# A change to a kernel

A Trainium2 kernel in raw Bass. Each change is traced through the code before it is run; then its result is given, and at the end why.

## The inputs

From the reference program:

~~~python
kernel_name = 'mk_seq_postln_d2_jaxref_r8_15b184'
~~~

The reference program's inputs, by name, type and shape:

~~~text
L0_attn_x: float32 [4, 1024, 128]
L0_attn_Wqkv: float32 [384, 128]
L0_attn_Wout: float32 [128, 128]
L0_ffn_Wg: float32 [8, 128]
L0_ffn_W1: float32 [8, 256, 128]
L0_ffn_W2: float32 [8, 256, 128]
L0_ffn_W3: float32 [8, 128, 256]
L1_attn_w_qkv: float32 [384, 128]
L1_attn_w_out: float32 [128, 128]
L1_attn_b_out: float32 [128]
L1_ffn_rW1: float32 [128, 256]
L1_ffn_rb1: float32 [256]
L1_ffn_rW2: float32 [256, 4]
L1_ffn_rb2: float32 [4]
L1_ffn_We1: float32 [4, 128, 512]
L1_ffn_be1: float32 [4, 512]
L1_ffn_We2: float32 [4, 512, 128]
L1_ffn_be2: float32 [4, 128]
~~~

## The kernel

This version passes the check below. Parts that the changes do not touch are left out, as marked.

~~~python
from contextlib import ExitStack
import numpy as np
import concourse.bass as bass
from concourse import mybir
ALU = mybir.AluOpType
ACT = mybir.ActivationFunctionType
AXX = mybir.AxisListType.X
F32 = mybir.dt.float32
F32R = mybir.dt.float32r
U32 = mybir.dt.uint32
P = 128
B, T, D, H = 4, 1024, 128, 16
DK = D // H
NTOK = B * T
CH = 512
TPC = CH // P
CPB = T // CH
KT = T // P
NT = NTOK // P
HG = 4
G = H // HG
NG = B * G
SLOT = 32
E0, F0 = 8, 256
E1, F1 = 4, 512
NH = E0 * F0 // P
assert NH == E1 * F1 // P
SCALE = float(DK) ** -0.5
CLIP = 10.0
EPS = 1e-5
NS = 2
NP = 4
AHEAD = 2
CP = 6
PAIRS = KT * HG
PAIRS_STEP = 2
SB = 3
HB = 4
LATE = (0, 2)
ROWS = 2 * SLOT
SUMS = H * CH // P
class Causal:
    HEADS = (0, 2, 1, 3)
    LEAD = 4
    SAVE_PREV, SAVE_0 = 1, 5
    def __init__(self, sem):
        self.n = 0
        pieces = []
        for qc in range(CPB):
            d = qc * TPC
            for kt in range(d):
                pieces += [("full", [(qc, kt, j, 0, CH)]) for j in self.HEADS]
            pieces += [("first", [(qc, d, j, 0, CH)]) for j in self.HEADS]
            pieces += [("edges", [(qc, d + 3, j, 0, P), (qc, d + 1, j, P, 3 * P)]) for j in self.HEADS]
            pieces += [("twins", [(qc, d + 2, j, 0, 2 * P), (qc, d + 2, j + 1, 2 * P, 2 * P)]) for j in (0, 2)]
        self.slots = [pieces[k:k + 3] for k in range(0, len(pieces), 3)]
        self.N = len(self.slots)
        assert len(pieces) == 3 * self.N and self.N % 2 == 0 and self.N % CP == 0
        self.last_kt = [qc * TPC + 2 for qc in range(CPB)]
        self.where, ends = {}, {}
        for n, slot in enumerate(self.slots):
            for bk, (_, parts) in enumerate(slot):
                for qc, kt, j, off, w in parts:
                    self.where[qc, kt, j] = n, bk, off, CH - w, w
                    ends[qc, kt] = n
        last = {(qc, kt): (kt == self.last_kt[qc], kt) for qc, kt in ends}
        self.blocks_at = [sorted((b for b in ends if ends[b] == n), key=lambda b: (b[0], last[b]))
                          for n in range(self.N)]
        self.V = len(ends)
        self.first_chunk = sum(b[0] == 0 for b in ends)
        self.clips = []
        for slot in self.slots:
            runs = []
            for bk, (kind, _) in enumerate(slot):
                if runs and runs[-1][0] == kind:
                    runs[-1][2] += 1
                else:
                    runs.append([kind, bk, 1])
            self.clips.append(runs)
        self.loads = 3 * HG
        self.stacks_loaded = [sem(f"l0_stacks_loaded{p}") for p in range(2)]
        self.zeroed = sem("l0_zeroed")
        self.v_staged = sem("l0_v_staged")
        self.scores_ready = sem("l0_scores_ready")
        self.exp_done = sem("l0_exp_done")
        self.clip_done = sem("l0_clip_done")
        self.pv_done = sem("l0_pv_done")
        self.o_saved = sem("l0_o_saved")
        self.o_kept = [sem(f"l0_o_kept{h}") for h in range(CPB)]
    def order_of(self, n):
        out = []
        for k in range(2):
            for bk, (_, parts) in enumerate(self.slots[n]):
                for qc, kt, j, off, w in parts[k:k + 1]:
                    out.append((bk, j, kt, (qc + 1) * CH - w, w, off))
        return out
    def read_by(self, n):
        k = n if n >= 0 else n + self.N
        return sum(len(b) for b in self.blocks_at[:k + 2]) - (0 if n >= 0 else self.V)
    def values_before(self, i):
        return self.V * i
class Full:
    HEADS = (0, 2, 1, 3)
    TURN_0, TURN_1 = 10, 2
    FIRST = PAIRS - 2 * PAIRS_STEP
    BESIDE_BACK = {6: (0, 1), 7: (2, 3), 8: (4, 5)}
    def __init__(self, sem):
        self.n = 1
        self.steps = [(qc, kt, qc * CH, CH, kt == KT - 1) for qc in range(CPB) for kt in range(KT)]
        self.S = len(self.steps)
        assert self.S % NP == 0 and self.S * PAIRS_STEP == PAIRS
        self.last = [s for s, x in enumerate(self.steps) if x[4]]
        self.E = HG * self.S
        self.gap = HG * (self.last[0] + 1)
        self.zeroed = sem("l1_zeroed")
        self.loads = 1 + HG
        self.stacks_loaded = [sem(f"l1_stacks_loaded{p}") for p in range(2)]
        self.v_staged = sem("l1_v_staged")
        self.ring_ready = sem("l1_ring_ready")
        self.ring_free = sem("l1_ring_free")
        self.half_ready = [sem(f"l1_half_ready{h}") for h in range(CPB)]
        self.halves_cut = [sem(f"l1_halves_cut{h}") for h in range(CPB)]
        self.upper_cut = sem("l1_upper_cut")
        self.negmax_ready = [sem(f"l1_negmax_ready{h}") for h in range(CPB)]
        self.aug_kept = [sem(f"l1_aug_kept{h}") for h in range(CPB)]
        self.aug_loaded = [[sem(f"l1_aug_loaded{p}{h}") for h in range(CPB)] for p in range(2)]
        self.scores_ready = sem("l1_scores_ready")
        self.exp_done = sem("l1_exp_done")
        self.pv_done = sem("l1_pv_done")
        self.o_saved = sem("l1_o_saved")
        self.o_kept = [sem(f"l1_o_kept{h}") for h in range(CPB)]
    def values_before(self, i):
        return NP + self.S * i
    def ring_base(self, i):
        return PAIRS * i + self.FIRST
    def ring_slot(self, k):
        return (self.FIRST + k) % 2
    def score_bank(self, e):
        return (e + (e >= self.gap)) % SB
    def score_room(self, e):
        n = e + (e >= self.gap)
        skipped = sum(g in (n - 2, n - 1) for g in (-1, self.gap))
        return e - 2 + skipped
    def pairs_at(self, s, nxt):
        first = PAIRS_STEP * (s - 2)
        if first < 0:
            return [(0, first + k + PAIRS) for k in range(PAIRS_STEP)]
        return [(1, first + k) for k in range(PAIRS_STEP)] if nxt else []
class Chain:
    def __init__(self, eng, sem):
        self.eng, self.sem, self.base, self.n = eng, sem, 0, 0
    def at(self, base):
        self.base, self.n = base, 0
    def link(self, ins, apart=None):
        self.n += 1
        ins.then_inc(self.sem, 1)
        self.eng.wait_ge(self.sem, self.base + self.n)
        if apart is not None:
            self.eng.sem_inc(apart, 1)
def build_program(nc, d, out):
    with ExitStack() as ctx:
        def sb(name, shape, dt=F32):
            return ctx.enter_context(nc.sbuf_tensor(name, shape, dt))
        def sem(name):
            return ctx.enter_context(nc.semaphore(name))
        with ExitStack() as overlay:
            bank = [overlay.enter_context(nc.psum_tensor(f"bank{i}", [P, CH], F32)) for i in range(4)]
            pair = [overlay.enter_context(nc.psum_tensor(f"hid_pair{i}", [P, 2, CH], F32)) for i in range(2)]
            hbank = [pair[0][:, 0, :], pair[0][:, 1, :], pair[1][:, 0, :], pair[1][:, 1, :]]
        with ExitStack() as overlay:
            causal_o = [overlay.enter_context(nc.psum_tensor(f"causal_o{h}", [P, CH], F32)) for h in range(CPB)]
            triple = [overlay.enter_context(nc.psum_tensor(f"triple{i}", [P, 3, CH], F32)) for i in range(2)]
        with ExitStack() as overlay:
            sbank = [overlay.enter_context(nc.psum_tensor(f"score{i}", [P, CH], F32)) for i in range(SB)]
            full_o = overlay.enter_context(nc.psum_tensor("full_o", [P, CH], F32))
            ring = [overlay.enter_context(nc.psum_tensor(f"max_pair{i}", [P, 2, CH], F32)) for i in range(2)]
        ident = sb("ident", [P, P])
        bound = sb("bound", [P, 2, P])
        expert_row = sb("expert_row", [2 * E0, E0, P], F32R)
        iota8 = sb("iota8", [P, E0])
        w_qkv0 = sb("w_qkv0", [P, 3, P])
        w_qkv1 = sb("w_qkv1", [P, 5, P])
        w_o = [sb(f"w_o{n}", [P, D]) for n in range(2)]
        b_o1 = sb("b_o1", [P, D])
        wg = sb("wg", [P, E0])
        w3 = sb("w3", [P, NH, P])
        rw1 = sb("rw1", [P, F0])
        rb1 = sb("rb1", [P, 2])
        rw2 = sb("rw2", [P, 2, E1])
        rb2 = sb("rb2", [P, E1])
        be1 = sb("be1", [P, NH])
        be2 = sb("be2", [P, E1])
        x_tm = sb("x_tm", [P, NT, D])
        v_all = sb("v_all", [P, NT, D])
        o_sb = [sb(f"o_sb{h}", [P, CH]) for h in range(CPB)]
        o_raw = sb("o_raw", [P, CH])
        o_rcp = sb("o_rcp", [P, CH])
        s_raw = sb("s_raw", [P, SUMS])
        s_rcp = sb("s_rcp", [P, SUMS])
        w_raw = [sb(f"w_raw{k}", [P, NH * P]) for k in range(2)]
        xt = [sb(f"xt{i}", [P, CH]) for i in range(2)]
        xt2 = xt[1]
        qk_hi = [sb(f"qk_hi{i}", [P, CH]) for i in range(4)]
        qk_lo = [sb(f"qk_lo{i}", [P, CH]) for i in range(4)]
        with ExitStack() as overlay:
            rh = overlay.enter_context(nc.sbuf_tensor("rh", [P, 2, CH], F32))
            hid_lo = [overlay.enter_context(nc.sbuf_tensor(f"hid_lo{i}", [P, CH], F32R)) for i in range(HB)]
            y_tmp = overlay.enter_context(nc.sbuf_tensor("y_tmp", [P, CH], F32))
        rope_a = sb("rope_a", [P, T])
        rope_b = sb("rope_b", [P, T])
        rot = [sb(f"rot{i}", [P, CH]) for i in range(4)]
        st6 = sb("st6", [P, 2, TPC, 6])
        mv = sb("mv", [P, 2, TPC, 2])
        rstd = sb("rstd", [P, 2, TPC])
        mhalf = sb("mhalf", [P, TPC])
        sc8 = sb("sc8", [P, TPC, 8])
        mx8 = sb("mx8", [P, TPC, 8])
        ix8 = sb("ix8", [P, TPC, 8], U32)
        ixf = sb("ixf", [P, TPC, 8])
        lead = sb("lead", [P, TPC])
        e_sm = sb("e_sm", [P, TPC, E1])
        p12 = sb("p12", [P, 2, TPC])
        gts = sb("gts", [P, 2, TPC, 8])
        g_halves = sb("g_halves", [P, TPC, 2 * E0])
        with ExitStack() as overlay:
            def osb(name, shape, dt=F32):
                return overlay.enter_context(nc.sbuf_tensor(name, shape, dt))
            k_st = [osb(f"k_st{p}", [P, HG, T], F32R) for p in range(2)]
            q_st = [osb(f"q_st{p}", [P, T], F32R) for p in range(2)]
            pad_rows = osb("pad_rows", [HG * H, T])
            v_st = [osb(f"v_st{p}", [P, KT, HG, SLOT]) for p in range(2)]
            negmax_h = osb("negmax_h", [P, CPB, 2, HG, TPC])
            negmax = osb("negmax", [P, CPB, HG, TPC])
            negmax2 = osb("negmax2", [P, CPB, 2, HG * TPC])
            negmax_t = osb("negmax_t", [P, CPB, SLOT])
            with ExitStack() as layer_only:
                cprobs = [layer_only.enter_context(nc.sbuf_tensor(f"cprobs{k}", [P, 3, CH], F32)) for k in range(CP)]
            with ExitStack() as layer_only:
                probs = [layer_only.enter_context(nc.sbuf_tensor(f"probs{k}", [P, HG, CH], F32)) for k in range(NP)]
        with ExitStack() as overlay:
# ... lines 241 to 248 left out
            with ExitStack() as layer_only:
                hid_hi = [layer_only.enter_context(nc.sbuf_tensor(f"hid_hi{i}", [P, CH], F32R)) for i in range(HB)]
# ... lines 251 to 254 left out
            with ExitStack() as layer_only:
                gate_rows = layer_only.enter_context(nc.sbuf_tensor("gate_rows", [E0, CH], F32))
# ... lines 257 to 261 left out
        q_scr0 = nc.dram_tensor("q_scr0", [B, P, 2, T], F32, kind="Internal").ap()
        k_scr0 = nc.dram_tensor("k_scr0", [B, H, 2, DK, T], F32, kind="Internal").ap()
        q_scr1 = nc.dram_tensor("q_scr1", [B, H, SLOT, T], F32, kind="Internal").ap()
        k_scr1 = nc.dram_tensor("k_scr1", [B, H, 3 * DK + 2, T], F32, kind="Internal").ap()
        o_scr = [nc.dram_tensor(f"o_scr{n}", [B, G, P, T], F32, kind="Internal").ap() for n in range(2)]
        rcp_scr = [nc.dram_tensor(f"rcp_scr{n}", [2, P, SUMS], F32, kind="Internal").ap() for n in range(2)]
        gate_scr = nc.dram_tensor("gate_scr", [2, E0, CH], F32, kind="Internal").ap()
        aug_scr = nc.dram_tensor("aug_scr", [2, CPB, P, SLOT], F32, kind="Internal").ap()
# ... lines 270 to 278 left out
        FILLS = 1
# ... lines 280 to 285 left out
        X_GROUPS = [(0,), (1,), (2, 3), (4, 5, 6, 7)]
        x_group = [k for k, cs in enumerate(X_GROUPS) for c in cs]
        class Stage:
            def __init__(self, n):
# ... lines 290 to 298 left out
                if n == 0:
                    self.x_in = [sem(f"st0_x_in{k}") for k in range(len(X_GROUPS))]
                    self.pair_stored = [sem(f"st0_pair_stored{p}") for p in range(2)]
                    return
                self.norm = sem(f"st{n}_norm")
                self.o_loaded = sem(f"st{n}_o_loaded")
# ... lines 305 to 352 left out
        FIRST = [(ident, "ident"), (w_qkv0, "w_qkv0")]
        CONSTS = [(bound, "bound"), (iota8, "iota8"), (w_o[0], "w_o0"), (w_o[1], "w_o1"), (expert_raw, "expert_row")]
        WEIGHTS = [(w_qkv1, "w_qkv1"), (wg, "wg"), (w3, "w3"), (rw1, "rw1"), (rb1, "rb1"), (rw2, "rw2"),
                   (be1, "be1"), (be2, "be2")]
        ALL_CONSTS = 16 * len(CONSTS)
        ALL_W = 16 * (len(WEIGHTS) + 2)
        x_tiles = d["x"].rearrange("(t p) c -> p t c", p=P)
        out_tiles = out.rearrange("(t p) c -> p t c", p=P)
        def bg(i):
            return i // G, i % G
        def rows_of(j):
            r = ROWS * (j * SLOT // ROWS)
            return r, slice(r, r + ROWS)
        def pe_slot_scores(pe, L, i, p, n):
            if n == 0:
                pe.wait_ge(L.stacks_loaded[p], 16 * L.loads * (i // 2 + 1))
            if not isinstance(i, int) or i > 0 or n >= 2:
                pe.wait_ge(L.exp_done, L.N * i + n - 1)
            for bk, j, kt, q0, w, off in L.order_of(n):
                r, rows = rows_of(j)
                last = nc.tensor.matmul(triple[n % 2][:, bk, off:off + w], k_st[p][rows, j, kt * P:(kt + 1) * P],
                                        q_st[p][rows, q0:q0 + w], start=True, stop=True, tile_position=(r, 0))
            last.then_inc(L.scores_ready, 1)
        def pe_slot_values(pe, L, i, p, n):
            for k, (qc, kt) in enumerate(L.blocks_at[n]):
                if k == 0:
                    pe.wait_ge(L.clip_done, L.N * i + n + 1)
                if kt == 0:
                    if qc == 0:
                        pe.wait_ge(L.v_staged, i + 1)
                    if not isinstance(i, int) or i > 0:
                        pe.wait_ge(L.o_saved, CPB * (i - 1) + qc + 1)
                for j in range(HG):
                    at, bk, off, c0, w = L.where[qc, kt, j]
                    last = nc.tensor.matmul(causal_o[qc][SLOT * j:SLOT * (j + 1), c0:c0 + w], v_st[p][:, kt, j, :],
                                            cprobs[at % CP][:, bk, off:off + w], start=(kt == 0),
                                            stop=(kt == L.last_kt[qc]), tile_position=(0, SLOT * j))
                last.then_inc(L.pv_done, 1)
        def pe_round(pe, L, i, p, nxt):
            for n in range(L.N):
                to = n + L.LEAD
                if to < L.N:
                    pe_slot_scores(pe, L, i, p, to)
                elif nxt:
                    pe_slot_scores(pe, L, i + 1, 1 - p, to - L.N)
                pe_slot_values(pe, L, i, p, n)
        def pe_causal(pe, L):
            for n in range(L.LEAD):
                pe_slot_scores(pe, L, 0, 0, n)
            pe_round(pe, L, 0, 0, True)
            with pe.Fori(0, NG // 2 - 1) as u:
                pe_round(pe, L, 2 * u + 1, 1, True)
                pe_round(pe, L, 2 * u + 2, 0, True)
            pe_round(pe, L, NG - 1, 1, False)
        def act_slot(act, L, i, n):
            if not isinstance(i, int) or i > 0 or n >= CP:
                act.wait_ge(L.pv_done, L.V * i + L.read_by(n - CP))
            act.wait_ge(L.scores_ready, L.N * i + n + 1)
            nc.scalar.activation(cprobs[n % CP][:, :, :], triple[n % 2][:, :, :], ACT.Exp,
                                 scale=SCALE).then_inc(L.exp_done, 1)
        def act_causal(act, L):
            for n in range(L.N):
                act_slot(act, L, 0, n)
            with act.Fori(1, NG) as i:
                for n in range(L.N):
                    act_slot(act, L, i, n)
# ... lines 419 to 439 left out
        def dve_save_o(dve, L, i, qc, blocks):
            dve.wait_ge(L.pv_done, blocks)
            if not isinstance(i, int) or i > 0:
                dve.wait_ge(L.o_kept[qc], 16 * i)
            nc.vector.tensor_copy(o_sb[qc][:, :], causal_o[qc][:, :]).then_inc(L.o_saved, 1)
        def dve_round(dve, L, i, prev):
            for n in range(L.N):
                dve_clip(dve, L, i, n)
                if prev and n == L.SAVE_PREV:
                    dve_save_o(dve, L, i - 1, 1, L.V * i)
                if n == L.SAVE_0:
                    dve_save_o(dve, L, i, 0, L.V * i + L.first_chunk)
        def dve_fill_values(dve, L):
            for p in range(2):
                nc.vector.memset(v_st[p][:, :, :, :], 0.0).then_inc(fills, 1)
            dve.wait_ge(fills, FILLS + 4 * L.n + 2)
            for p in range(2):
                nc.vector.memset(v_st[p][:, :, :, DK:DK + 1], 1.0).then_inc(fills, 1)
        def dve_rcp(dve, st, f):
            dve.wait_ge(st.s_loaded, 16 * (f + 1))
            if not isinstance(f, int) or f > 0:
                dve.wait_ge(st.rcp_kept, 16 * f)
            nc.vector.reciprocal(s_rcp[:, :], s_raw[:, :]).then_inc(st.rcp_done, 1)
        def dve_causal(dve, L):
            dve_round(dve, L, 0, False)
            dve_round(dve, L, 1, True)
            with dve.Fori(2, NG - 1) as i:
                dve_round(dve, L, i, True)
            dve_rcp(dve, stages[1], 0)
            dve_round(dve, L, NG - 1, True)
            dve_save_o(dve, L, NG - 1, 1, L.V * NG)
        def pool_stage_v(pool, L, i, p):
            b, g = bg(i)
            src = v_all[:, bass.ds(b * KT, KT), bass.ds(g * HG * DK, HG * DK)].rearrange("p t (j c) -> p t j c", c=DK)
            nc.gpsimd.tensor_copy(v_st[p][:, :, :, 0:DK], src).then_inc(L.v_staged, 1)
        def pool_first_values(pool, L):
            pool.wait_ge(fills, FILLS + 4 * (L.n + 1))
            for p in range(2):
                pool_stage_v(pool, L, p, p)
        def pool_next_values(pool, L):
            with pool.Fori(0, NG // 2 - 1) as u:
                for p in range(2):
                    pool.wait_ge(L.pv_done, L.values_before(2 * u + p + 1))
                    pool_stage_v(pool, L, 2 * u + p + 2, p)
        def pool_causal(pool, L):
            for p in range(2):
                nc.gpsimd.memset(k_st[p][:, :, :].bitcast(F32), 0.0).then_inc(L.zeroed, 1)
            nc.gpsimd.memset(pad_rows[:, :], 0.0).then_inc(pads_set, 1)
            pool.wait_ge(stages[0].v_saved, 2 + CPB)
            pool_first_values(pool, L)
            pool.wait_ge(stages[0].v_saved, 2 * B + 2)
            pool.wait_ge(pads_stored, 16 * DK)
            nc.gpsimd.memset(pad_rows[:, :], 1.0).then_inc(pads_set, 1)
            pool_next_values(pool, L)
        def sp_load_causal(sp, L, i, p, heads=range(HG)):
            b, g = bg(i)
            for j in heads:
                keys = k_scr0[bass.ds(b, 1), bass.ds(g * HG + j, 1), :, :, :].rearrange("b h t c n -> (b h t c) n")
                sp.dma_start(k_st[p][SLOT * j:SLOT * (j + 1), j, :].bitcast(F32),
                             keys[:, None, :].broadcast_to([2 * DK, 2, T])).then_inc(L.stacks_loaded[p], 16)
                queries = q_scr0[bass.ds(b, 1), bass.ds(g * HG * DK + j * DK, DK), :, :].rearrange(
                    "b c t n -> (b c t) n")
                for t in range(2):
                    r = SLOT * j + 2 * DK * t
                    sp.dma_start(q_st[p][r:r + 2 * DK, :].bitcast(F32), queries).then_inc(L.stacks_loaded[p], 16)
        def sp_store_pads(sp):
            sp.wait_ge(pads_set, 1)
            for c in range(3 * DK, SLOT):
                sp.dma_start(q_scr1[:, :, c, :].rearrange("b h n -> (b h) n"),
                             pad_rows[:, :]).then_inc(pads_stored, 16)
            sp.wait_ge(pads_set, 2)
            for c in range(3 * DK, 3 * DK + 2):
                sp.dma_start(k_scr1[:, :, c, :].rearrange("b h n -> (b h) n"),
                             pad_rows[:, :]).then_inc(pads_stored, 16)
        def sp_keep_o(sp, L, i, qc):
            b, g = bg(i)
            sp.wait_ge(L.o_saved, CPB * i + qc + 1)
            sp.dma_start(o_scr[L.n][bass.ds(b, 1), bass.ds(g, 1), :, qc * CH:(qc + 1) * CH].rearrange(
                "b g c n -> (b g c) n"), o_sb[qc][:, :]).then_inc(L.o_kept[qc], 16)
        def heads_of(L, b, hh):
            return o_scr[L.n][bass.ds(b, 1), :, :, hh * CH:(hh + 1) * CH].rearrange("b g (j r) n -> (b g j) r n", j=HG)
        def sp_load_sums(sp, st, L, f, b, hh):
            if not isinstance(f, int) or f > 0:
                sp.wait_ge(st.rcp_done, f)
            sp.wait_ge(L.o_kept[hh], 16 * G * (b + 1))
            sums = heads_of(L, b, hh)[:, DK, :].rearrange("h (x n) -> h x n", n=SUMS)
            sp.dma_start(s_raw[:, :], sums).then_inc(st.s_loaded, 16)
        def sp_load_o(sp, st, L, f, b, hh):
            sp.wait_ge(st.rcp_done, f + 1)
            kept = rcp_scr[L.n][hh, :, :]
            sp.dma_start(kept, s_rcp[:, :]).then_inc(st.rcp_kept, 16)
            if not isinstance(f, int) or f > 0:
                sp.wait_ge(st.ot_ready, f)
            sp.sem_inc(apart_sp, 1)
            sp.wait_ge(st.rcp_kept, 16 * (f + 1))
            sp.sem_inc(apart_sp, 1)
            sp.dma_start(o_raw[:, :], heads_of(L, b, hh)[:, 0:DK, :]).then_inc(st.o_loaded, 16)
            rows = kept.rearrange("(h x) n -> h (x n)", h=H)
            sp.dma_start(o_rcp[:, :], rows[:, None, :].broadcast_to([H, DK, CH])).then_inc(st.o_loaded, 16)
        def sp_causal(sp, L):
            sp_keep_o(sp, L, 0, 0)
            sp.wait_ge(L.scores_ready, L.N)
            sp_load_causal(sp, L, 2, 0)
            sp_store_pads(sp)
            sp_keep_o(sp, L, 0, 1)
            sp_keep_o(sp, L, 1, 0)
            sp.wait_ge(L.scores_ready, 2 * L.N)
            sp_load_causal(sp, L, 3, 1)
            for t, name in WEIGHTS:
                sp.dma_start(t[tuple(slice(None) for _ in t.shape)], d[name]).then_inc(w_loaded, 16)
            sp.dma_start(b_o1[:, :], d["b_o1"].broadcast_to([P, D])).then_inc(w_loaded, 16)
            sp.dma_start(rb2[:, :], d["rb2"].broadcast_to([P, E1])).then_inc(w_loaded, 16)
            sp_keep_o(sp, L, 1, 1)
            for k, name in enumerate(("w1", "w2")):
                sp.dma_start(w_raw[k][:, :], d[name]).then_inc(raw_loaded[k], 16)
            sp.dma_start(rope_a[:, :], d["rope_a"]).then_inc(rope_loaded, 16)
            sp.dma_start(rope_b[:, :], d["rope_b"]).then_inc(rope_loaded, 16)
            sp_keep_o(sp, L, 2, 0)
            def next_round(i, k):
                sp.wait_ge(L.scores_ready, L.N * (i - 1))
                sp_load_causal(sp, L, i, k)
                sp_keep_o(sp, L, i - 2, 1)
                sp_keep_o(sp, L, i - 1, 0)
            with sp.Fori(1, NG // 2 - 2) as u:
                for k in range(2):
                    next_round(2 * u + 2 + k, k)
            sp_load_sums(sp, stages[1], L, 0, 0, 0)
            next_round(NG - 2, 0)
            next_round(NG - 1, 1)
            sp_keep_o(sp, L, NG - 2, 1)
            sp_load_o(sp, stages[1], L, 0, 0, 0)
            sp_load_sums(sp, stages[1], L, 1, 0, 1)
            sp_keep_o(sp, L, NG - 1, 0)
            sp_keep_o(sp, L, NG - 1, 1)
            sp.wait_ge(pads_stored, 16 * (DK + 2))
        def pair_of(m):
            qt, half, j = m // HG, m // 2 % 2, m % 2
            return qt, half, (j, j + 2)
        def pe_pair(pe, L, i, p, m, pos, slot):
            if not isinstance(pos, int) or pos > 1:
                pe.wait_ge(L.ring_free, pos - 1)
            qt, half, heads = pair_of(m)
            for k, j in enumerate(heads):
                r, rows = rows_of(j)
                last = nc.tensor.matmul(ring[slot][:, k, :], q_st[p][rows, qt * P:(qt + 1) * P],
                                        k_st[p][rows, j, half * CH:(half + 1) * CH], start=True, stop=True,
                                        tile_position=(r, 0))
            last.then_inc(L.ring_ready, 1)
        def pe_score(pe, L, i, p, e):
            s, j = e // HG, L.HEADS[e % HG]
            qc, kt, q0, w, _ = L.steps[s]
            if j == 0 and kt == 0:
                pe.wait_ge(L.aug_loaded[p][qc], 16 * 2 * (i // 2 + 1))
            if not isinstance(i, int) or i > 0 or L.score_room(e) > 0:
                pe.wait_ge(L.exp_done, L.E * i + L.score_room(e))
            r, rows = rows_of(j)
            nc.tensor.matmul(sbank[L.score_bank(e)][:, :], k_st[p][rows, j, kt * P:(kt + 1) * P],
                             q_st[p][rows, q0:q0 + w], start=True, stop=True,
                             tile_position=(r, 0)).then_inc(L.scores_ready, 1)
        def pe_full_values(pe, L, i, p, s, part):
            qc, kt, q0, w, last_step = L.steps[s]
            if part == 0:
                pe.wait_ge(L.exp_done, L.E * i + HG * (s + 1))
                if s == 0:
                    pe.wait_ge(L.v_staged, i + 1)
                if kt == 0 and (qc > 0 or not isinstance(i, int) or i > 0):
                    pe.wait_ge(L.o_saved, CPB * i + qc)
            cols = slice(part * CH // 2, (part + 1) * CH // 2)
            for j in range(HG):
                last = nc.tensor.matmul(full_o[SLOT * j:SLOT * (j + 1), cols], v_st[p][:, kt, j, :],
                                        probs[s % NP][:, j, cols], start=(kt == 0 and part == 0),
                                        stop=(last_step and part == 1),
                                        tile_position=(0, SLOT * j))
            if part == 1:
                last.then_inc(L.pv_done, 1)
        def pe_full_round(pe, L, i, p, nxt):
            k = 0
            base = L.ring_base(i)
            for s in range(L.S):
                to = s + AHEAD
                ahead = (i, p, to) if to < L.S else (i + 1, 1 - p, to - L.S) if nxt else None
                pairs = L.pairs_at(s, nxt)
                for part in range(2):
                    if pairs:
                        up, m = pairs[part]
                        if up and m == 0:
                            pe.wait_ge(L.stacks_loaded[1 - p], 16 * L.loads * ((i + 1) // 2 + 1))
                        pe_pair(pe, L, i + up, (1 - p) if up else p, m, base + k, L.ring_slot(k))
                        k += 1
                    if ahead:
                        for e in range(2):
                            pe_score(pe, L, ahead[0], ahead[1], HG * ahead[2] + 2 * part + e)
                    pe_full_values(pe, L, i, p, s, part)
        def first_pairs(L):
            return range(1 + max(m for ms in L.BESIDE_BACK.values() for m in ms), L.FIRST)
        def pe_pair_beside_back(pe, L, n):
            for m in L.BESIDE_BACK.get(n, ()):
                if m == 0:
                    pe.wait_ge(L.stacks_loaded[0], 16 * L.loads)
                pe_pair(pe, L, 0, 0, m, m, m % 2)
        def pe_full(pe, L):
            for m in first_pairs(L):
                pe_pair(pe, L, 0, 0, m, m, m % 2)
            for e in range(HG * AHEAD):
                pe_score(pe, L, 0, 0, e)
            pe_full_round(pe, L, 0, 0, True)
            for i in range(1, NG):
                pe_full_round(pe, L, i, i % 2, i < NG - 1)
        def act_full_exp(act, L, i, s):
            act.wait_ge(L.pv_done, i * L.S + s + 1)
            for j in range(HG):
                e = HG * s + j
                act.wait_ge(L.scores_ready, L.E * i + e + 1)
                nc.scalar.activation(probs[s % NP][:, L.HEADS[j], :], sbank[L.score_bank(e)][:, :], ACT.Exp,
                                     scale=SCALE).then_inc(L.exp_done, 1)
        def act_save_o(act, L, i, qc, s):
            act.wait_ge(L.pv_done, NP + i * L.S + s + 1)
            if not isinstance(i, int) or i > 0:
                act.wait_ge(L.o_kept[qc], 16 * i)
            nc.scalar.activation(o_sb[qc][:, :], full_o[:, :], ACT.Copy).then_inc(L.o_saved, 1)
        def act_full_round(act, L, i, nxt):
            for s, (qc, kt, q0, w, last_step) in enumerate(L.steps):
                to = s + AHEAD
                if to < L.S:
                    act_full_exp(act, L, i, to)
                elif nxt:
                    act_full_exp(act, L, i + 1, to - L.S)
                if last_step:
                    act_save_o(act, L, i, qc, s)
        def act_full(act, L):
            nc.scalar.activation(e_sm[:, 0, 0:1], mhalf[:, 0:1], ACT.Exp)
            for s in range(AHEAD):
                act_full_exp(act, L, 0, s)
            act_full_round(act, L, 0, True)
            with act.Fori(0, NG // 2 - 1) as u:
                act_full_round(act, L, 2 * u + 1, True)
                act_full_round(act, L, 2 * u + 2, True)
            act_full_round(act, L, NG - 1, False)
        def dve_pair(dve, L, m, pos, slot):
            qt, half, heads = pair_of(m)
            dve.wait_ge(L.ring_ready, pos + 1)
            nc.vector.tensor_reduce(negmax_h[:, qt // TPC, half, heads[0]:heads[1] + 1:2, qt % TPC],
                                    ring[slot][:, :, :], AXX, ALU.max, negate=True).then_inc(L.ring_free, 1)
        def dve_negmax(dve, L, i, half, pos):
            dve.wait_ge(L.ring_free, pos + 1)
            if not isinstance(i, int) or i > 0:
                dve.wait_ge(L.halves_cut[half], i)
            nc.vector.tensor_tensor(negmax[:, half, :, :], negmax_h[:, half, 0, :, :], negmax_h[:, half, 1, :, :],
                                    ALU.min).then_inc(L.half_ready[half], 1)
        def dve_turn(dve, L, i, half):
            dve.wait_ge(L.halves_cut[half], i + 1)
            if not isinstance(i, int) or i > 0:
                dve.wait_ge(L.aug_kept[half], 16 * i)
            nc.vector.transpose(negmax_t[:, half, :],
                                negmax2[:, half, :, :].rearrange("p h n -> p (h n)")).then_inc(L.negmax_ready[half], 1)
        def pool_cut(pool, L, i, half):
            flat = negmax[:, half, :, :].rearrange("p j t -> p (j t)")
            pool.wait_ge(L.half_ready[half], i + 1)
            if not isinstance(i, int) or i > 0:
                pool.wait_ge(L.negmax_ready[half], i)
            pool.sem_inc(apart_pool, 1)
            nc.gpsimd.tensor_copy(negmax2[:, half, 0, :].bitcast(F32R), flat).then_inc(L.upper_cut, 1)
            pool.wait_ge(L.upper_cut, CPB * i + half + 1)
            nc.gpsimd.tensor_tensor(negmax2[:, half, 1, :].bitcast(F32R), flat, negmax2[:, half, 0, :],
                                    ALU.subtract).then_inc(L.halves_cut[half], 1)
        def dve_full_round(dve, L, i, nxt):
            k = 0
            base = L.ring_base(i)
            for s in range(L.S):
                for up, m in L.pairs_at(s, nxt):
                    dve_pair(dve, L, m, base + k, L.ring_slot(k))
                    if (m + 1) % (PAIRS // CPB) == 0:
                        dve_negmax(dve, L, i + up, (m + 1) // (PAIRS // CPB) - 1, base + k)
                    k += 1
                if s == L.TURN_1:
                    dve_turn(dve, L, i, 1)
                if nxt and s == L.TURN_0:
                    dve_turn(dve, L, i + 1, 0)
        def dve_pair_beside_back(dve, L, n):
            for m in L.BESIDE_BACK.get(n, ()):
                dve_pair(dve, L, m, m, m % 2)
# ... lines 721 to 733 left out
        def pool_clear_full(pool, L):
            pool.wait_ge(stages[1].h_ready, 2 * B * SPC)
            for p in range(2):
                nc.gpsimd.memset(k_st[p][:, :, :].bitcast(F32), 0.0).then_inc(L.zeroed, 1)
# ... lines 738 to 750 left out
        def sp_load_full(sp, L, i, p):
            b, g = bg(i)
            for j in range(HG):
                r = SLOT * j
                sp.dma_start(k_st[p][r:r + 3 * DK + 2, j, :].bitcast(F32),
                             k_scr1[bass.ds(b, 1), bass.ds(g * HG + j, 1), :, :].rearrange("b h c n -> (b h) c n")
                             ).then_inc(L.stacks_loaded[p], 16)
            sp.dma_start(q_st[p][:, :].bitcast(F32),
                         q_scr1[bass.ds(b, 1), bass.ds(g * HG, HG), :, :].rearrange("b h c n -> (b h) c n")
                         ).then_inc(L.stacks_loaded[p], 16)
        def sp_load_aug(sp, L, i, p, half):
            sp.wait_ge(L.negmax_ready[half], i + 1)
            sp.dma_start(aug_scr[p, half, :, :], negmax_t[:, half, :]).then_inc(L.aug_kept[half], 16)
            sp.wait_ge(L.aug_kept[half], 16 * (i + 1))
            kept = aug_scr[p, half, :, :].rearrange("(x h j t) n -> h j t x n", x=P // SLOT, h=2, j=HG)
            for k in range(2):
                r = 3 * DK + k
                sp.dma_start(q_st[p][r:r + SLOT * (HG - 1) + 1:SLOT, half * CH:(half + 1) * CH].bitcast(F32),
                             kept[k]).then_inc(L.aug_loaded[p][half], 16)
        def sp_first_full(sp, L):
            for p in range(2):
                sp.wait_ge(L.zeroed, p + 1)
                sp_load_full(sp, L, p, p)
# ... lines 774 to 794 left out
        def pe_turn_tiles(dst, src):
            for t in range(TPC):
                last = nc.tensor.transpose(dst[:, t * P:(t + 1) * P], src[:, t, :], ident[:, :])
            return last
        def pe_qkv(st, w, x, par):
            for a in range(2):
                nc.tensor.matmul(hbank[2 * par + a], w[:, a, :], x[:, :], start=True, stop=True)
            for t in range(TPC):
                last = nc.tensor.matmul(bank[par][:, t * P:(t + 1) * P], x[:, t * P:(t + 1) * P], w[:, 2, :],
                                        start=True, stop=True)
            last.then_inc(st.qkv_ready, 1)
        def sp_store_halves(sp, st, c, b, hh):
            sp.wait_ge(st.halves_lo, 2 * (c + 1))
            sp.wait_ge(st.halves_hi, 2 * (c + 1))
            for a, scr, order in ((0, q_scr1, "hhl"), (1, k_scr1, "hlh")):
                for t, what in enumerate(order):
                    src = qk_hi[a] if what == "h" else qk_lo[a]
                    dst = scr[bass.ds(b, 1), :, DK * t:DK * (t + 1), hh * CH:(hh + 1) * CH].rearrange(
                        "b h c n -> (b h) c n")
                    sp.dma_start(dst, src[:, :]).then_inc(st.stored, 16)
        STORES = 6 * 16
        def sp_store_pair(sp, st, c, b, hh):
            sp.wait_ge(st.halves_lo, 2 * (c + 1))
            sp.wait_ge(st.halves_hi, 2 * (c + 1))
            for a in range(2):
                for t, half in enumerate((qk_hi, qk_lo)):
                    n = slice(hh * CH, (hh + 1) * CH)
                    dst = q_scr0[b, :, t, n] if a == 0 else k_scr0[b, :, t, :, n]
                    sp.dma_start(dst, half[2 * hh + a][:, :]).then_inc(st.pair_stored[hh], 16)
        PAIR = 4 * 16
# ... lines 825 to 831 left out
        SPC = NH
# ... lines 833 to 837 left out
        def wait_used(eng, signal, count):
            if not isinstance(count, int) or count > 0:
                eng.wait_ge(signal, count)
        def slice_of(n):
            return slice(n * P, (n + 1) * P)
        def pe_hidden(pe, st, c, par, n, layer):
            pe.wait_ge(st.s_done, c * SPC + n + 1 + h_banks[layer] - h_apart[layer][n])
            if n == 0:
                pe.wait_ge(st.x_lower, c + 1)
            if layer == 0:
                pe.wait_ge(st.u_done, c * SPC + n + 1)
            for k in range(2 if layer == 0 else 1):
                for a, (w, x) in enumerate(((w_hi[k], x_hi[par]), (w_lo[k], x_hi[par]), (w_hi[k], x_lo[par]))):
                    last = nc.tensor.matmul(hbank[2 * k + h_of[layer][n]], w[:, slice_of(n)], x[:, :], start=(a == 0),
                                            stop=(a == 2))
            last.then_inc(st.h_ready, 1)
        def pe_gate_rows(pe, st, c, e, layer):
            if e == 0:
                pe.wait_ge(st.gate_t, c + 1)
            pe.wait_ge(st.gbc_saved, c * n_exp[layer] + e + 1)
            nc.tensor.matmul(bank[1][:, :], expert_row[:, e, :], gate_t[:, :], start=True,
                             stop=True).then_inc(st.gbc_ready, 1)
        def pe_beside(pe, st, n, back, front, par, layer):
# ... lines 861 to 887 left out
            if front is not None:
                if n == pl.o_proj:
                    pe.wait_ge(st.ot_ready, front + 1)
                    if layer == 0 and back is not None:
                        wait_used(pe, st.v_saved, back)
                    for t in range(TPC):
# ... lines 894 to 927 left out
        def pe_gate_step(pe, st, c, n, layer):
            per = SPC // n_exp[layer]
            if layer == 1 and n % per == per - 2:
                pe_gate_rows(pe, st, c, n // per, layer)
        def pe_product(pe, st, c, n):
            pe.wait_ge(st.hid_ready, c * SPC + n + 1)
            nc.tensor.matmul(bank[0][:, :], w3[:, n, :], hid[n % 2][:, :], start=(n == 0),
                             stop=(n == SPC - 1)).then_inc(st.y_done, 1)
        def pe_split_product(pe, st, c, n):
            per = SPC // E1
            e, f = n // per, n % per
            if f == 0:
                wait_used(pe, st.y_used, c * E1 + e - 1)
            pe.wait_ge(st.hid_ready, c * SPC + n + 1)
            hi, lo = hid_hi[n % HB], hid_lo[n % HB]
            for a, (w, x) in enumerate(((w_hi[1], hi), (w_lo[1], hi), (w_hi[1], lo))):
                last = nc.tensor.matmul(y_bank[e % 2], w[:, slice_of(n)], x[:, :], start=(f == 0 and a == 0),
                                        stop=(f == per - 1 and a == 2))
            last.then_inc(st.y_done, 1)
        def pe_chunk(pe, st, c, par, back, front, layer):
# ... lines 948 to 977 left out
        def act_beside(act, st, n, back, front, par, layer):
            pl = plan[layer]
            if back is not None:
                if n == pl.x2_turn:
                    act.wait_ge(st.xt2_turned, back + 1)
                    nc.scalar.activation(xt2[:, :], bank[2][:, :], ACT.Copy).then_inc(st.xt2_ready, 1)
                if layer == 0 and n in (pl.k, pl.v):
                    a = 0 if n == pl.k else 1
                    act.wait_ge(st.rot_sum, 2 * back + a + 1)
# ... lines 987 to 1012 left out
        def act_gate_rows(act, st, c, e, layer):
            act.wait_ge(st.gbc_ready, c * n_exp[layer] + e + 1)
            wait_used(act, st.y_used, c * E1 + e - 1)
            nc.scalar.activation(gate_bc[e % 2], bank[1][:, :], ACT.Copy).then_inc(st.gbc_saved, 1)
        def act_aside(act, st, c, n, back, front, par, layer):
            per = SPC // n_exp[layer]
            act_beside(act, st, n, back, front, par, layer)
            if layer == 1 and n % per == per - 2:
                act_gate_rows(act, st, c, n // per, layer)
        def act_chunk(act, st, c, par, back, front, layer):
# ... lines 1023 to 1058 left out
        def dve_stats(c_, x, k, signal):
            for t in range(TPC):
                ins = nc.vector.bn_stats(st6[:, k, t, :], x[:, t, :])
            c_.link(ins, apart)
            for t in range(TPC):
                ins = nc.vector.bn_aggr(mv[:, k, t, :], st6[:, k, t, :])
            ins.then_inc(signal, 1)
        def dve_normalise(x, o, k):
            for t in range(TPC):
                ins = nc.vector.tensor_scalar(o[:, t, :], x[:, t, :], mv[:, k, t, 0:1], rstd[:, k, t:t + 1],
                                              ALU.subtract, ALU.mult)
            return ins
        def dve_top2(dve, ch, st, c, layer):
            dve.wait_ge(st.router_in, c + 1)
# ... lines 1073 to 1084 left out
        def dve_best(ch):
            for t in range(TPC):
                ins = nc.vector.max(mx8[:, t, :], sc8[:, t, :])
            ch.link(ins, apart)
            for t in range(TPC):
                ins = nc.vector.max_index(ix8[:, t, :], mx8[:, t, :], sc8[:, t, :])
            ch.link(ins)
            ch.link(nc.vector.tensor_copy(ixf[:, :, :], ix8[:, :, :]))
# ... lines 1093 to 1105 left out
        def dve_spread(ch, st, layer):
# ... lines 1107 to 1113 left out
            if layer == 0:
                total.then_inc(st.gates, 1)
                return
            ch.link(total)
            ch.link(nc.vector.tensor_copy(g_halves[:, :, 0:E0].bitcast(F32R), gts[:, 0, :, :]))
            nc.vector.tensor_tensor(g_halves[:, :, E0:2 * E0].bitcast(F32R), gts[:, 0, :, :], g_halves[:, :, 0:E0],
                                    ALU.subtract).then_inc(st.gates, 1)
        def dve_beside(dve, st, n, back, front, par, layer):
            pl = plan[layer]
            fc, bc = dve_front[0], dve_back[0]
            if back is not None:
# ... lines 1125 to 1142 left out
                for a, at in enumerate((pl.q, pl.k)):
                    if n == at:
                        dve.wait_ge(st.qk_ready, 2 * back + a + 1)
                        half = slice(par * CH, (par + 1) * CH)
                        nc.vector.tensor_tensor(rot[2 * a][:, :], bank[2][:, :], rope_a[:, half], ALU.mult)
                        nc.vector.tensor_tensor(rot[2 * a + 1][:, :], bank[3][:, :], rope_b[:, half],
# ... lines 1149 to 1188 left out
        BACK_LINKS = 2
        FRONT_LINKS = [11, 16]
# ... lines 1191 to 1204 left out
        def dve_chunk(dve, st, c, par, back, front, layer):
            per = SPC // n_exp[layer]
            for n in range(SPC):
                e = n // per
                if layer == 0:
                    if e % 2 == 0 and n % per == 0:
                        dve.wait_ge(st.gate_in[e // 2], 16 * (c + 1))
                    wait_used(dve, st.y_done, c * SPC + n - 1)
# ... lines 1213 to 1219 left out
                else:
# ... lines 1221 to 1225 left out
                    nc.vector.tensor_tensor(hid_lo[n % HB][:, :], act_s[n % 2][:, :], hid_hi[n % HB][:, :].bitcast(F32),
                                            ALU.subtract).then_inc(st.hid_ready, 1)
                    if n % per == LATE[1] and (n > per or back is not None):
                        dve_weigh(dve, st, c if n > per else back, (e - 1) % E1)
                m = n - LATE[layer]
# ... lines 1231 to 1261 left out
        def pool_rstd(pool, pc, wait, sig, k, val):
            pool.wait_ge(wait, val)
            pool.sem_inc(apart_pool, 1)
            pc.link(nc.gpsimd.tensor_scalar(rstd[:, k, :], mv[:, k, :, 1], EPS, None, ALU.add))
            nc.gpsimd.tensor_tensor(rstd[:, k, :], rstd[:, k, :], mhalf[:, :], ALU.pow).then_inc(sig, 1)
        def pool_back(pool, pc, st, c, layer):
            pool_rstd(pool, pc, st.stats2, st.rstd2, 1, c + 1)
            if layer == 0:
                for a in range(2):
                    pool.wait_ge(st.rot_done, 2 * c + a + 1)
                    nc.gpsimd.tensor_tensor(rot[2 * a][:, :], rot[2 * a][:, :], rot[2 * a + 1][:, :],
                                            ALU.add).then_inc(st.rot_sum, 1)
        def pool_end(pool, st, layer):
# ... lines 1275 to 1284 left out
            for c in (2 * B - 2, 2 * B - 1):
                if layer == 0 and c == 2 * B - 1:
                    pool_clear_full(pool, layers[1])
                pc.at(2 + 2 * (2 * B - 2) + c - (2 * B - 2))
                pool_back(pool, pc, st, c, layer)
        @block.sync
        def _(sp):
            def load_x(c):
                tiles = slice(c * TPC, (c + 1) * TPC)
                sp.dma_start(x_tm[:, tiles, :], x_tiles[:, tiles, :]).then_inc(st.x_in[x_group[c]], 16)
            st = stages[0]
            for t, name in FIRST:
                sp.dma_start(t[tuple(slice(None) for _ in t.shape)], d[name]).then_inc(first_loaded, 16)
            for c in range(2 * B):
                load_x(c)
            for t, name in CONSTS:
                sp.dma_start(t[tuple(slice(None) for _ in t.shape)], d[name]).then_inc(const_loaded, 16)
            for b in range(B):
                for hh in range(2):
# ... lines 1304 to 1316 left out
            def keep_gates(c):
                sp.wait_ge(st.gate_t, c + 1)
                sp.dma_start(gate_scr[c % 2, :, :], gate_rows[:, :]).then_inc(st.gates_kept, 16)
                sp.wait_ge(st.gates_kept, 16 * (c + 1))
            def load_gates(c, pairs):
                for k in pairs:
                    if c > 0:
                        sp.wait_ge(st.u_done, NS + (c - 1) * SPC + (k + 1) * (SPC // (E0 // 2)))
                    rows = gate_scr[c % 2, 2 * k:2 * k + 2, :]
                    sp.dma_start(gate_all[k][:, :, :], rows[None, :, :].broadcast_to([P, 2, CH])).then_inc(st.gate_in[k], 16)
            def store_chunk(c):
                sp_store_halves(sp, st, c, c // 2, c % 2)
                sp.wait_ge(st.stored, STORES * (c + 1))
                sp.wait_ge(st.v_saved, c + 1)
                sp.wait_ge(st.x_kept, c + 1)
                sp.sem_inc(st.done, 1)
            LAST = 2 * B - 1
# ... lines 1334 to 1358 left out
            def store_out(c):
                sp.wait_ge(st.norm2, c + 1)
                sp.dma_start(out_tiles[:, bass.ds(c * TPC, TPC), :], x_out[:, :, :]).then_inc(st.stored, 16)
                sp.wait_ge(st.stored, 16 * (c + 1))
                sp.sem_inc(st.done, 1)
# ... lines 1364 to 1377 left out
        def _(pool):
            nc.gpsimd.memset(mhalf[:, :], -0.5).then_inc(fills, 1)
            pool_causal(pool, layers[0])
            pool_end(pool, stages[1], 0)
            pool_full(pool, layers[1])
            pool_end(pool, stages[2], 1)
# ... lines 1384 to 1456 left out
_IN_NAMES = ["x", "ident", "bound", "expert_row", "iota8", "w_qkv0", "w_qkv1", "w_o0", "w_o1", "rope_a",
             "rope_b", "b_o1", "wg", "w1", "w2", "w3", "rw1", "rb1", "rw2", "rb2", "we1", "be1", "we2", "be2"]
def _layout(i):
# ... lines 1460 to 1468 left out
    o["iota8"] = np.tile(np.arange(E0, dtype=f), (P, 1))
    w = a["L0_attn_Wqkv"].reshape(3, P, D)
    o["w_qkv0"] = c(w.transpose(2, 0, 1))
    w = a["L1_attn_w_qkv"].reshape(3, H, DK // 2, 2, D)
    rows = [np.concatenate([w[s, :, :, t], w[s, :, :, t]], axis=1).reshape(P, D) for s in range(2) for t in range(2)]
    rows.append(a["L1_attn_w_qkv"][2 * P:])
    o["w_qkv1"] = c(np.stack(rows).transpose(2, 0, 1))
    inv = (f(1.0) / np.power(f(10000.0), np.arange(0, DK, 2, dtype=f) / f(DK))).astype(f)
    ang = np.outer(np.arange(T, dtype=f), inv).astype(f)
    cos, sin = np.cos(ang).astype(f).T, np.sin(ang).astype(f).T
    o["rope_a"] = c(np.tile(np.concatenate([cos, sin]), (H, 1)))
    o["rope_b"] = c(np.tile(np.concatenate([-sin, cos]), (H, 1)))
# ... lines 1481 to 1494 left out
    o["be2"] = c(a["L1_ffn_be2"].T)
    return {k: c(o[k]) for k in _IN_NAMES}
def kernel(**inputs):
    import concourse.bacc as _bacc
    from concourse.bass_utils import run_bass_kernel_spmd as _run
    nc = _bacc.Bacc("TRN2", target_bir_lowering=False, num_devices=1)
    arrays = {f"in_{k}": v for k, v in _layout(inputs).items()}
    aps = {k: nc.dram_tensor(f"in_{k}", arrays[f"in_{k}"].shape, F32, kind="ExternalInput").ap() for k in _IN_NAMES}
    out = nc.dram_tensor("out_dram", (NTOK, D), F32, kind="ExternalOutput").ap()
    build_program(nc, aps, out)
    r = _run(nc, [arrays], core_ids=[0])
    return np.asarray(r.results[0]["out_dram"]).reshape(B, T, D)
~~~

## The check

Each version is built for the chip and then run in the instruction-level simulator with its race detector on. The run must end, and the outputs must be finite and agree with the reference within bounds. A version can fail by a data race, a semaphore race, a deadlock, NaN or inf, wrong values, a read of memory that it has not written, or a refusal by the build. The simulator fills memory that was never written with NaN and refuses most reads of bytes that still belong to an earlier tile.

## Change 1, to the kernel above

~~~diff
--- before.py
+++ after.py
@@ -100,7 +100,7 @@
     def values_before(self, i):
         return self.V * i
 class Full:
-    HEADS = (0, 2, 1, 3)
+    HEADS = (1, 3, 0, 2)
     TURN_0, TURN_1 = 10, 2
     FIRST = PAIRS - 2 * PAIRS_STEP
     BESIDE_BACK = {6: (0, 1), 7: (2, 3), 8: (4, 5)}
@@ -572,6 +572,8 @@
             sp_keep_o(sp, L, NG - 1, 0)
             sp_keep_o(sp, L, NG - 1, 1)
             sp.wait_ge(pads_stored, 16 * (DK + 2))
+        def slot_rows(j):
+            return SLOT * j, slice(SLOT * j, SLOT * (j + 1))
         def pair_of(m):
             qt, half, j = m // HG, m // 2 % 2, m % 2
             return qt, half, (j, j + 2)
@@ -580,7 +582,7 @@
                 pe.wait_ge(L.ring_free, pos - 1)
             qt, half, heads = pair_of(m)
             for k, j in enumerate(heads):
-                r, rows = rows_of(j)
+                r, rows = slot_rows(j)
                 last = nc.tensor.matmul(ring[slot][:, k, :], q_st[p][rows, qt * P:(qt + 1) * P],
                                         k_st[p][rows, j, half * CH:(half + 1) * CH], start=True, stop=True,
                                         tile_position=(r, 0))
@@ -588,11 +590,11 @@
         def pe_score(pe, L, i, p, e):
             s, j = e // HG, L.HEADS[e % HG]
             qc, kt, q0, w, _ = L.steps[s]
-            if j == 0 and kt == 0:
+            if e % HG == 0 and kt == 0:
                 pe.wait_ge(L.aug_loaded[p][qc], 16 * 2 * (i // 2 + 1))
             if not isinstance(i, int) or i > 0 or L.score_room(e) > 0:
                 pe.wait_ge(L.exp_done, L.E * i + L.score_room(e))
-            r, rows = rows_of(j)
+            r, rows = slot_rows(j)
             nc.tensor.matmul(sbank[L.score_bank(e)][:, :], k_st[p][rows, j, kt * P:(kt + 1) * P],
                              q_st[p][rows, q0:q0 + w], start=True, stop=True,
                              tile_position=(r, 0)).then_inc(L.scores_ready, 1)
~~~

### Trace

1. Hunks, in order.
 - `Full.HEADS` becomes `(1, 3, 0, 2)`. This sets the head order of layer 1 scores, which touches `sbank`, the `k_st`/`q_st` rows read, and the `probs` slices that ACT writes.
 - New helper `slot_rows(j)`, giving start 32j and rows 32j..32j+31.
 - `pe_pair` takes `slot_rows`. This touches operands from `q_st`, `k_st`, `tile_position`, and output `ring`.
 - `pe_score`: the `aug_loaded` wait moves from `j == 0` to `e % HG == 0`.
 - `pe_score` also takes `slot_rows`.

2. HEADS consumers. PE uses `L.HEADS[e % HG]`, and ACT writes `probs[s % NP][:, L.HEADS[j], :]` with `e = HG * s + j`. For e=0 both name head 1, bank 0; e=1 is head 3, bank 1; e=2 is head 0, bank 2; e=3 is head 2, bank 0. Values read `probs[s % NP][:, j, cols]` with `v_st[p][:, kt, j, :]` after `exp_done` reaches `L.E * i + HG * (s + 1)`, which covers all four heads in any order. The permutation agrees on both sides.

3. The aug wait. Could a score read rows 24 and 25 of `q_st` before the maxima arrive? With the new order head 0 comes third, so a wait left at `j == 0` would have let heads 1 and 3 run first. The new test fires at e=0 (s=0, qc=0, kt=0) and at e=32 (s=8, qc=1, kt=0), ahead of all four heads. The count is 32*(i//2+1): two DMAs of 16 per round and parity, so i=0 gives 32, i=2 gives 64, and i=15 gives 256. Closed by `if e % HG == 0 and kt == 0:`.

4. Does dropping 64 rows to 32 lose product terms? `sp_load_full` writes `k_st[p][r:r + 3 * DK + 2, j, :]`, that is rows 32j..32j+25, for head j only; everything else in that plane stays at the zero of `pool_clear_full`. In the old 64-row slice the neighbouring slot's keys were therefore zero and contributed nothing. The new slice keeps all 26 live rows plus six zero rows. The query side is loaded on all 128 rows, its rows 24..31 from the pads. The sums are unchanged, and every byte read is a subset of what was read before, under the same names.

5. Operand legality. Row starts are 0, 32, 64, 96 with K=32, and both operands start on the same partition as `tile_position=(r, 0)`. The output has 128 partitions from 0, so column 0. The Trainium skill, on TensorE's row/col tiling, names exactly 0/32/64/96 as positions and reports four row tiles with K=32, N=512. For row 96 start plus 32 is 128, within the array. N is 512 fp32, one bank. For dtype, both operands remain F32R as before.

6. Four row tiles can now overlap where two could before. Can different row tiles meet in one PSUM bank? The PSUM page forbids that without synchronisation.
 - In `pe_pair`, k=0 and k=1 are separate banks. `FIRST` is 32-4=28, so `ring_slot(k)` has the parity of m: k=0 is m=28 slot 0, k=1 is m=29 slot 1, and k=4 is m=0 slot 0. The first pairs use `m % 2` too. Since j is `m % 2`, ring 0 always carries heads 0 and 2, and ring 1 heads 1 and 3, so each ring bank sees one row tile throughout layer 1. Reuse also waits for `ring_free` at pos-1, whose reduce consumed the pair two positions back.
 - In `pe_score`, bank 0 gets head 1 (row 32) at e=0 and head 2 (row 64) at e=3. Room at e=3: n=3, e-2=1, no skip, so `exp_done` must reach 1 and exp 0 has read bank 0. At e=32: n=33, bank 0; the previous occupant is n=30 (e=30), and room is 30 plus one skip = 31, which is exp 30 done. At e=63: n=64, bank 1; the occupant is e=60, and room is 61. At the next round's e=0, room is -2+1=-1, giving 63 exps; the last bank 0 user is n=63, e=62. Closed.
 - `full_o` is written with 128-row operands in column tiles, unchanged by the diff.

7. Single increment on the last matmul of a pair. Heads 1 and 3 now run in tiles 32 and 96, and only the second increments `ring_ready`. The TensorE page says matmuls in different tiles complete in program order, so the increment covers both.

8. Aug writes against pair reads. Pairs need rows 24, 25 of `q_st` still zero. `sp_load_aug` waits for `negmax_ready`, which follows `halves_cut`, `half_ready`, `ring_free` and `ring_ready` of that half's pairs. The half selects query columns, so the other half's pairs read other columns. The shrunken row range only removes reads. Each score still increments `scores_ready` once, so totals stay at 64 per round; the reload waits in `sp_full` are left out.

9. Layer 0 keeps `rows_of` and `Causal.HEADS`, and the new helper is defined before its users run.

10. Weighing. No fault was found. The riskiest new access is a score from a different row tile into a bank still being used, closed by `pe.wait_ge(L.exp_done, L.E * i + L.score_room(e))`; next is the early score, closed by the moved aug wait. The remaining doubt is a builder rule on 32-row F32R tiles at row 96, which the skill supports as positions. The forecast is a pass.

Verdict before the run: it passes the check (chance of passing: 90 in 100).

### Result

The version passed the check. It also gave the right result on a Trainium2 chip.

## Why change 1 passed

A near version failed with a data race:

~~~text
RaceCondition: Single-core race (core 0)
READ(q_st0) without proper synchronization with prior op WRITE(q_st0) that updates l1_aug_loaded00 to 16, but this READ only waited on l1_aug_loaded00 >= 0. The prior op is SDMA packets on HWDGE queue of SP (qSPDynamicHW) engines 0,1,2,3 (#429 on engine 0).
Prior Instruction I-781 :  SP DMACopy wait:S[l1_aug_kept0]>=16 out=[dt.float32@q_st0_set+24576:[[32768, 4], [32, 16], [1, 32]]] in=[dt.float32@aug_scr_set:[[32, 16], [1024, 4], [1, 32]]] queue=qSPDynamicHW mode=Copy oob_is_err=True cce_op=AluOpType.bypass single_packet=False ant_dge_precooked=False  update:S[l1_aug_loaded00]+=16
[cut]
~~~

From that version to this one:

~~~diff
--- before.py
+++ after.py
@@ -591,5 +591,5 @@
             s, j = e // HG, L.HEADS[e % HG]
             qc, kt, q0, w, _ = L.steps[s]
-            if j == 0 and kt == 0:
+            if e % HG == 0 and kt == 0:
                 pe.wait_ge(L.aug_loaded[p][qc], 16 * 2 * (i // 2 + 1))
             if not isinstance(i, int) or i > 0 or L.score_room(e) > 0:
~~~

The easiest break was the wait for the two maxima rows. The old test, `if j == 0 and kt == 0:`, worked with `HEADS = (0, 2, 1, 3)` because head 0 opened each half. With `(1, 3, 0, 2)` head 0 is third: `e = 2` and `e = 34`. Under the old test heads 1 and 3 would issue before `pe.wait_ge(L.aug_loaded[p][qc], ...)`. The new `if e % HG == 0 and kt == 0:` fires at `e = 0` and `e = 32`, ahead of all four heads.

The near version keeps the old test, and that line is the only difference. Its message names a read of `q_st0` that waited on `l1_aug_loaded00 >= 0`, against DMA I-781, which raises it to 16. That DMA's offset, 24576 = 24 × 1024, with step 32768, is row 24 of each 32-row slot: 24, 56, 88, 120. The reading instruction is not printed; it is likely the first head 1 score, whose rows 32 to 63 include 56.

The deciding rule comes from the code and the message: an SP DMA's rows are ordered before a PE read by a wait on its semaphore, here 32 for both DMAs. The narrower row slice is sound because `k_st` plane `j` is zero outside slot `j`, and the four row tiles never meet in one bank unordered.

The trace in hindsight. The forecast was right. Step 3 decided it, and predicted the near version's fault exactly: with a `j == 0` test heads 1 and 3 run early. Recounted: waits of 32, 64 and 256 for i = 0, 2 and 15; `score_room` of 1, 31, 61 and -1 for e = 3, 32, 63 and 0; `FIRST` = 28. The result settles step 10's doubt about 32-row F32R tiles at row 96: the build accepted them, and the chip run was correct. Step 8 left the reload waits of `sp_full` open; they are not printed, and the pass shows only that no race was reported.

To carry over. When a change reorders the heads of a loop, check every wait guarded by a particular head's number, and confirm that it still runs before the first read of the data it covers.
